# A change to a kernel

A Trainium2 kernel in Tile for eight cores. Each change is traced through the code before it is run; then its result is given, and at the end why.

## The inputs

From the reference program:

~~~python
kernel_name = 'mk_vit_tower_cls_d1_tok_img1024_r4_2f946e'
~~~

The reference program's inputs, by name, type and shape, before any split over the cores:

~~~text
x: bfloat16 [64, 3, 96, 96]
cls_tok: bfloat16 [1, 1, 256]
L0_tok_W: bfloat16 [768, 256]
L0_tok_b: bfloat16 [256]
L0_attn_norm1_w: bfloat16 [256]
L0_attn_norm1_b: bfloat16 [256]
L0_attn_wq: bfloat16 [256, 256]
L0_attn_bq: bfloat16 [256]
L0_attn_wk: bfloat16 [256, 256]
L0_attn_bk: bfloat16 [256]
L0_attn_wv: bfloat16 [256, 256]
L0_attn_bv: bfloat16 [256]
L0_attn_wg: bfloat16 [256, 256]
L0_attn_bg: bfloat16 [256]
L0_attn_wo: bfloat16 [256, 256]
L0_attn_bo: bfloat16 [256]
L0_attn_gn_w: bfloat16 [256]
L0_attn_gn_b: bfloat16 [256]
L0_attn_norm2_w: bfloat16 [256]
L0_attn_norm2_b: bfloat16 [256]
L0_attn_w_in: bfloat16 [256, 1364]
L0_attn_b_in: bfloat16 [1364]
L0_attn_w_out: bfloat16 [682, 256]
L0_attn_b_out: bfloat16 [256]
L0_ffn_gate_w: bfloat16 [64, 256]
L0_ffn_gate_bias: bfloat16 [64]
L0_ffn_eg_w: bfloat16 [64, 128, 256]
L0_ffn_eu_w: bfloat16 [64, 128, 256]
L0_ffn_ed_w: bfloat16 [64, 256, 128]
L0_ffn_sg_w: bfloat16 [256, 256]
L0_ffn_su_w: bfloat16 [256, 256]
L0_ffn_sd_w: bfloat16 [256, 256]
~~~

## The kernel

This version passes the check below. Parts that the changes do not touch are left out, as marked.

~~~python
import numpy as np
from concourse import bass, mybir
BF, F16, F32 = mybir.dt.bfloat16, mybir.dt.float16, mybir.dt.float32
ACT = mybir.ActivationFunctionType
ALU = mybir.AluOpType
AX = mybir.AxisListType
EPS = 1e-5
TILES = [(0, 111), (112, 111), (224, 74)]
FCH = [(j * 128, min(128, 682 - j * 128)) for j in range(6)]
T = 298
def input_shard_spec():
    ax = ("core_a", "core_b", "hbm")
    return {"x": (ax, None, None, None), "L0_ffn_eg_w": (ax, None, None), "L0_ffn_eu_w": (ax, None, None),
            "L0_ffn_ed_w": (ax, None, None)}
def _consts():
    import ml_dtypes
    ident = np.eye(128, dtype=np.float32)
    gamma = 1.0 - 2.0 ** (-5.0 - np.arange(16))
    tok = np.arange(111)
    img, pos = tok // 37, tok % 37
    diff = pos[None, :] - pos[:, None]
    ok = (img[None, :] == img[:, None]) & (diff >= 0)
    D = np.zeros((128, 4, 2, 2, 111), np.float32)
# ... lines 24 to 54 left out
def kernel(tc, ins, outs):
    nc = tc.nc
    out = outs[0]
    C = {k: nc.inline_tensor(v, name="cst_" + k) for k, v in _consts().items()}
    w = {k.replace("L0_attn_", "").replace("L0_ffn_", "").replace("L0_", ""): v for k, v in ins.items()}
    from contextlib import ExitStack
    ENG = mybir.EngineType
    I32 = mybir.dt.int32
    with ExitStack() as es:
        cp = es.enter_context(tc.tile_pool(name="const", bufs=1))
        sp = es.enter_context(tc.tile_pool(name="work", bufs=1))
        dp = es.enter_context(tc.tile_pool(name="dram", bufs=1, space=bass.MemoryType.DRAM))
        def load(eng, shape, src, name, dt=BF):
            t = cp.tile(shape, dt, name=name)
            eng.dma_start(out=t[:], in_=src)
            return t
        epst = cp.tile([128, 2], F32, name="epst")
        nc.vector.memset(epst[:, 0:1], EPS)
        nc.vector.memset(epst[:, 1:2], EPS * EPS)
        zero = cp.tile([128, 256], BF, name="zero")
        nc.vector.memset(zero[:], 0.0)
        xs = cp.tile([96, 3, 8, 96], BF, name="xs", tag="xs")
        xv = w["x"].rearrange("b c (g py) w -> c b g (py w)", py=8)
        blob = cp.tile([128, 698], BF, name="blob")
        tokw = cp.tile([128, 6, 256], BF, name="tokw")
        tv = w["tok_W"].rearrange("(k p) e -> p k e", p=128)
        for c in range(3):
            nc.sync.dma_start(out=xs[:, c].rearrange("p py w -> p (py w)"), in_=xv[c])
            if c == 0:
                nc.sync.dma_start(out=blob[:, 0:698], in_=C["blob"][:, :])
        nc.sync.dma_start(out=tokw[:], in_=tv)
        identb, identh = blob[:, 0:128], blob[:, 128:256].bitcast(F16)
        lists, ind = blob[0:64, 256:386], blob[0:2, 386:498]
        slotrow, iot, par = blob[0:1, 498:562], blob[0:64, 562:692].bitcast(F32), blob[:, 692:696].bitcast(F32)
        clsb = cp.tile([2, 256], BF, name="clsb")
        nc.sync.dma_start(out=clsb[0:1, :], in_=w["cls_tok"].rearrange("a b e -> (a b) e"))
        nc.sync.dma_start(out=clsb[1:2, :], in_=w["tok_b"][None, :])
        vecs = [cp.tile([32, 128], BF, name=f"vecs{a}") for a in range(2)]
        for t in vecs:
            nc.gpsimd.memset(t[:], 0.0)
        VI = {}
# ... lines 96 to 110 left out
        rows = cp.tile([1, 3, 256], BF, name="rows")
        W = {}
        wen = cp.tile([128, 8, 3, 256], BF, name="wen", tag="big")
        def load_experts(a, b):
            nc.sync.dma_start(out=wen[:, a:b, 0, :], in_=w["eg_w"][a:b].rearrange("l i h -> i l h"))
            nc.sync.dma_start(out=wen[:, a:b, 1, :], in_=w["eu_w"][a:b].rearrange("l i h -> i l h"))
            nc.sync.dma_start(out=wen[:, a:b, 2, :], in_=w["ed_w"][a:b].rearrange("l (p k) i -> p l (k i)", k=2))
        W["wv"] = load(nc.sync, [128, 2, 256], w["wv"].rearrange("(k p) e -> p k e", p=128), "wv")
        load_experts(0, 2)
        for k in ["wq", "wk", "wg"]:
            W[k] = load(nc.sync, [128, 2, 256], w[k].rearrange("(k p) e -> p k e", p=128), k)
        nc.sync.dma_start(out=rows[:, 0, :], in_=w["bv"][None, :])
        load_experts(2, 4)
        Dm = load(nc.sync, [128, 4, 444], C["D"][:, :].rearrange("p (r f) -> p r f", r=4), "Dm", F16)
        load_experts(4, 8)
        W["wo"] = load(nc.sync, [128, 2, 256], w["wo"].rearrange("(k p) e -> p k e", p=128), "wo")
        nc.sync.dma_start(out=rows[:, 1, :], in_=w["bo"][None, :])
        w_in = load(nc.sync, [128, 2, 1364], w["w_in"].rearrange("(k p) e -> p k e", p=128), "w_in")
        w_out = cp.tile([128, 6, 256], BF, name="w_out")
        nc.sync.dma_start(out=w_out[:, 0:5, :], in_=w["w_out"][0:640, :].rearrange("(k p) e -> p k e", p=128))
        nc.sync.dma_start(out=w_out[0:42, 5, :], in_=w["w_out"][640:682, :])
        nc.sync.dma_start(out=rows[:, 2, :], in_=w["b_out"][None, :])
        gw = load(nc.sync, [64, 256], w["gate_w"][:, :], "gw")
        gbias = cp.tile([128, 64], BF, name="gbias")
        nc.sync.dma_start(out=gbias[:], in_=w["gate_bias"][None, :].broadcast_to([128, 64]))
        wsn = cp.tile([128, 2, 3, 256], BF, name="wsn")
        nc.sync.dma_start(out=wsn[:, :, 0, :], in_=w["sg_w"].rearrange("(c p) h -> p c h", p=128))
        nc.sync.dma_start(out=wsn[:, :, 1, :], in_=w["su_w"].rearrange("(c p) h -> p c h", p=128))
        for c in range(2):
            nc.sync.dma_start(out=wsn[:, c, 2, :].rearrange("p (k i) -> p k i", k=2),
                              in_=w["sd_w"][:, c * 128:c * 128 + 128].rearrange("(p k) i -> p k i", k=2))
        tri = load(nc.sync, [128, 160], C["tri"][:, :], "tri", F16)
        pinned = cp.tile([1, 1], F32, name="pinned")
        onesr = cp.tile([1, 128], BF, name="onesr")
        nc.gpsimd.memset(onesr[:], 1.0)
        def pin(func, dep):
            nc.scalar.activation(pinned[:], dep, func, bias=epst[0:1, 0:1], scale=0.0)
        pin(ACT.Sqrt, epst[0:1, 0:1])
        V = lambda k, j=0: vec[VI[k] // 32][:, VI[k] % 32 + j:VI[k] % 32 + j + 1]
        with tc.tile_pool(name="psA", bufs=2, space=bass.MemoryType.PSUM) as ps, \
                tc.tile_pool(name="psS", bufs=1, space=bass.MemoryType.PSUM) as psS, \
                tc.tile_pool(name="wk", bufs=2) as wk:
            def padded(name, width=T):
                t = sp.tile([128, 2, width], F16, name=name)
                nc.gpsimd.memset(t[:, :, 111:112], 0.0)
                nc.gpsimd.memset(t[:, :, 223:224], 0.0)
                return t
            pT = sp.tile([128, 6, 8, 37], BF, name="pT")
            nc.vector.memset(pT[:, :, :, 0:1], 0.0)
            xnT, x2T, xT = padded("xnT"), padded("x2T"), padded("xT")
            sTp = [cp.tile([128, 4, 462], F16, name="sT0"), sp.tile([128, 4, 462], F16, name="sT1")]
            for t in sTp:
                nc.gpsimd.memset(t[:, :, 444:462], 0.0)
            comb = sp.tile([128, 3, 64], F16, name="comb")
            nc.gpsimd.memset(comb[:], 0.0)
            onec = cp.tile([128, 1], F16, name="onec")
            nc.gpsimd.memset(onec[:], 1.0)
            c64 = cp.tile([128, 64], F16, name="c64")
            nc.gpsimd.memset(c64[:], 64.0)
            ones64 = cp.tile([64, 64], BF, name="ones64")
            nc.gpsimd.memset(ones64[:], 1.0)
            combT = sp.tile([64, 336], F16, name="combT")
            nc.gpsimd.memset(combT[:, T:], 0.0)
            lst = sp.tile([1, 72], I32, name="lst")
            nc.gpsimd.memset(lst[:], 0)
            wsT = sp.tile([128, 2, 6, 128], BF, name="wsT")
            weT = sp.tile([128, 8, 6, 128], BF, name="weT")
            wall = dp.tile([4, 8, 2, 128, 768], BF, name="wall")
            mvs = [sp.tile([128, 3, 2], F32, name=f"mv{i}") for i in range(2)]
# ... lines 180 to 182 left out
            def rsqrt(dst, src, tmp):
                nc.vector.tensor_scalar(dst.bitcast(I32), src.bitcast(I32), -0.5, float(0x5F3759DF), op0=ALU.mult, op1=ALU.add)
                for _ in range(2):
                    nc.vector.scalar_tensor_tensor(tmp, dst, -0.5, dst, op0=ALU.mult, op1=ALU.mult)
                    nc.vector.tensor_tensor(tmp, tmp, src, op=ALU.mult)
                    nc.vector.scalar_tensor_tensor(dst, tmp, 1.5, dst, op0=ALU.add, op1=ALU.mult)
            def prep_out(wp, dst, e1):
                e1(dst[:, 0:4], wp[:, 0:4])
                e1(dst[:, 4:6].rearrange("p a f -> p (a f)").rearrange("p (h k) -> p k h", k=2), wp[:, 4:6])
            def prep_in(src, tag):
                wp = (psS if tag[0] == "S" else ps).tile([128, 6, 128], BF, tag=tag, name="wp")
                sv = src.rearrange("p a f -> p (a f)")
                for b in range(6):
                    nc.tensor.transpose(wp[:, b, :], sv[:, b * 128:b * 128 + 128], identb[:])
                return wp
            def prep(src, dst, tag, e1):
                prep_out(prep_in(src, tag), dst, e1)
# ... lines 200 to 203 left out
            def send(pc):
                cc.remote_dma_broadcast_einops(wall[pc], weT[:, 2 * pc:2 * pc + 2].rearrange("p l a f -> p l (a f)"),
                                               remote_sem=recv, repeat="R p l f -> S R l p f")
            def tr2(z, n):
                tp = [ps.tile([128, 112], F16, tag="AB"[ch], name="p" + "AB"[ch]) for ch in range(2)]
                for ch in range(2):
                    nc.tensor.transpose(tp[ch][:, :n], z[:n, ch * 128:(ch + 1) * 128], identh[0:n, 0:n])
                return tp
            def warm(k):
                for _ in range(k):
                    nc.tensor.matmul(dummy[:], zero[:, 0:128], zero[:], start=True, stop=True)
            def warm2(k):
                for j in range(k):
                    d = ps.tile([128, 256], F32, tag="AB"[j % 2], name="p" + "AB"[j % 2])
                    nc.tensor.matmul(d[:], zero[:, 0:128], zero[:], start=True, stop=True)
            def affine(tp, n, t0, dst, kw, kb):
                nc.scalar.activation(dst[:, 0, t0:t0 + n], tp[0][:, :n], ACT.Identity, bias=V(kb, 0), scale=V(kw, 0))
                nc.vector.tensor_scalar(dst[:, 1, t0:t0 + n], tp[1][:, :n], V(kw, 1), V(kb, 1), op0=ALU.mult, op1=ALU.add)
            def vec_prep(a):
                vps = ps.tile([128, 32], BF, tag="A", name="pA")
                nc.tensor.transpose(vps[:], vecs[a][:], identb[0:32, 0:32])
                vec[a] = cp.tile([128, 32], F32, name=f"vec{a}")
                vc(vec[a][:], vps[:])
            man = es2.enter_context(tc.manual_schedule(engines={ENG.PE, ENG.DVE, ENG.Activation, ENG.Pool}))
            dummy = psS.tile([128, 256], F32, tag="S3", name="dummy")
            warm(11)
            xr = sp.tile([96, 3, 6, 8, 16], BF, name="xr")
            hp = [psS.tile([128, 256], F32, tag=f"S{i}", name=f"hp{i}") for i in range(3)]
            pv = pT[:].rearrange("p k b t -> p k (b t)")
            h = [sp.tile([128, 256], F32, name=f"h{i}") for i in range(3)]
            x0 = [sp.tile([128, 256], F32, name=f"x0{i}") for i in range(3)]
            def patch_in(c):
                vc(xr[:, c], xs[:, c].rearrange("p py (gw px) -> p gw py px", px=16))
                pp = ps.tile([128, 6, 96], BF, tag="A", name="pA")
                for g in range(6):
                    nc.tensor.transpose(pp[:, g, :], xr[:, c, g].rearrange("p py px -> p (py px)"), identb[0:96, 0:96])
                return pp
            def patch_out(c, pp):
                for half in range(2):
                    dst = pT[:, c * 2 + half, :, 1:37].rearrange("p b (gh gw) -> p gw b gh", gw=6)
                    src = pp[:].rearrange("p gw (b gh ph) -> p ph gw b gh", b=8, gh=6)[:, half]
                    (vc if c == 1 else ac)(dst, src)
            def embed(i, kc):
                t0, n = TILES[i]
                nc.tensor.matmul(hp[i][:n], pv[:, kc, i * 111:i * 111 + n], tokw[:, kc, :], start=kc == 0, stop=False)
# ... lines 249 to 259 left out
            wvc = cp.tile([128, 2, 256], F16, name="wvc")
            mwv = cp.tile([128, 32], F32, name="mwv")
            bvc = cp.tile([1, 256], F16, name="bvc")
            mbv = cp.tile([1, 16], F32, name="mbv")
            wv3 = W["wv"][:].rearrange("p k (h d) -> p (k h) d", d=16)
            bv3 = rows[:, 0, :].rearrange("p (h d) -> p h d", d=16)
            nc.vector.tensor_reduce(mwv[:], wv3, AX.X, ALU.add)
            nc.vector.scalar_tensor_tensor(wvc[:].rearrange("p k (h d) -> p (k h) d", d=16), mwv[:].unsqueeze(2).broadcast_to([128, 32, 16]),
                                           -1.0 / 16, wv3, op0=ALU.mult, op1=ALU.add)
            rsx = [sp.tile([128, 1], F32, name=f"rsx{i}") for i in range(3)]
            mv1, zs, rz = [], [], []
            for i, (t0, n) in enumerate(TILES):
# ... lines 272 to 274 left out
                st = wk.tile([128, 6], F32, tag="st")
                mv = sp.tile([128, 2], F32, name=f"mvx{i}")
                r2 = sp.tile([128, 1], F32, name=f"rsz{i}")
# ... lines 278 to 283 left out
            def ln1z(i):
                n = TILES[i][1]
                nc.vector.reciprocal(rz[i][:n], rz[i][:n])
                z = wk.tile([128, 256], F16, tag="z", name="z")
                nc.vector.tensor_scalar(z[:n], hp[i][:n], mv1[i][:n, 0:1], rz[i][:n], op0=ALU.subtract, op1=ALU.mult)
                return tr2(z, n)
            dummy = psS.tile([128, 256], F32, tag="S3", name="dummy1")
            vec_prep(0)
            bkm = cp.tile([128, 2], F32, name="bkm")
            bkm0 = cp.tile([128, 2], F32, name="bkm0")
# ... lines 294 to 313 left out
            def x0f(i):
                n = TILES[i][1]
                nc.gpsimd.tensor_scalar(x0[i][:n], h[i][:n], mv1[i][:n, 0:1], rsx[i][:n], op0=ALU.subtract, op1=ALU.mult)
            x0f(0)
            qT = sp.tile([128, 2, T], F16, name="qT")
            kT = [sp.tile([128, 2, T], F16, name=f"kT{j}") for j in range(2)]
            gate = sp.tile([128, 2, T], F16, name="gate")
            gatew = sp.tile([128, 2, T], F16, name="gatew")
            gateb = sp.tile([128, 2, T], F16, name="gateb")
            def pr(wm, ch, tag):
                p = ps.tile([128, T], F32, tag=tag, name="p" + tag)
                for k in range(2):
                    nc.tensor.matmul(p[:], W[wm][:, k, ch * 128:ch * 128 + 128], xnT[:, k, :], start=k == 0, stop=k == 1)
                return p
            def vproj(i, tag, e):
                t0, n = TILES[i]
                vp = ps.tile([128, 256], F32, tag=tag, name="p" + tag)
                for k in range(2):
                    nc.tensor.matmul(vp[:n], xnT[:, k, t0:t0 + n], wvc[:, k, :], start=k == 0, stop=False)
                nc.tensor.matmul(vp[:n], onesr[:, :n], bvc[:], start=False, stop=True)
                v = sp.tile([128, 256], F16, name=f"v{i}")
                e(v[:n], vp[:n])
                return v
# ... lines 337 to 346 left out
            nc.vector.tensor_reduce(mbv[:], bv3, AX.X, ALU.add)
            nc.vector.scalar_tensor_tensor(bvc[:].rearrange("p (h d) -> p h d", d=16), mbv[:].unsqueeze(2).broadcast_to([1, 16, 16]),
                                           -1.0 / 16, bv3, op0=ALU.mult, op1=ALU.add)
            prep_out(wp1, weT[:, 1], ac)
# ... lines 351 to 369 left out
            gb32 = cp.tile([128, 64], F32, name="gb32")
# ... lines 371 to 375 left out
            def scores(i, rows):
                t0, n = TILES[i]
                for r in rows:
                    t = psS.tile([128, 4, 111], F32, tag=f"S{r}", name="sps")
                    for ch in range(2):
                        for j in range(2):
                            nc.tensor.matmul(t[:n, ch * 2 + j, :n], kT[j][r * 32:r * 32 + 32, ch, t0:t0 + n],
                                             qT[r * 32:r * 32 + 32, ch, t0:t0 + n], start=True, stop=True)
                    sps[i, r] = t
            q3 = lambda a, n: a.rearrange("p (a q) -> p a q", a=4)[:, :, :n]
            def raw(i, r):
                n = TILES[i][1]
                t = wk.tile([128, 444], F16, tag="raw", name="raw")
                ac(q3(t[:n], n), sps[i, r][:n, :, :n])
                raws[i, r] = t
            def mask(i, r):
                n = TILES[i][1]
                src = q3(raws[i, r][:n], n) if r % 2 else sps[i, r][:n, :, :n]
                nc.vector.tensor_tensor(q3(sTp[i % 2][:n, r, 0:444], n), src, q3(Dm[:n, r, :], n), op=ALU.mult)
            def av(i):
                n = TILES[i][1]
                rp = rps[i] = ps.tile([128, 256], F32, tag="B", name="pB")
                for hd in range(16):
                    ch, r, j = hd // 8, (hd % 8) // 2, hd % 2
                    c0 = (ch * 2 + j) * 111
                    nc.tensor.matmul(rp[:, hd * 16:hd * 16 + 16], sTp[i % 2][:n, r, c0:c0 + 128], vs[i][:n, hd * 16:hd * 16 + 16],
                                     start=True, stop=True)
                sq = sqs[i] = wk.tile([128, 256], F32, tag="sq", name="sq")
                nc.scalar.activation(sq[:n], rp[:n], ACT.Square, scale=0.25)
            def proj0(i):
                t0, n = TILES[i]
                ap_ = aps[i] = ps.tile([128, 256], F32, tag="A", name="pA")
                for ch in range(2):
                    nc.tensor.matmul(ap_[:n], gateb[:, ch, t0:t0 + n], W["wo"][:, ch, :], start=ch == 0, stop=False)
                nc.tensor.matmul(ap_[:n], onesr[:, :n], rows[:, 1, :], start=False, stop=False)
            def red(i):
                n = TILES[i][1]
                var = vars_[i] = wk.tile([128, 16], F32, tag="var", name="var")
                nc.vector.tensor_reduce(var[:n], sqs[i][:n].rearrange("p (h d) -> p h d", d=16), AX.X, ALU.add)
                nc.scalar.activation(var[:n], var[:n], ACT.Sqrt, bias=epst[:n, 0:1])
            def gnm(i):
                n = TILES[i][1]
                var = vars_[i]
                nc.vector.reciprocal(var[:n], var[:n])
                gn = gns[i] = wk.tile([128, 256], F16, tag="z", name="gn")
                nc.vector.tensor_tensor(gn[:n].rearrange("p (h d) -> p h d", d=16), rps[i][:n].rearrange("p (h d) -> p h d", d=16),
                                        var[:n].unsqueeze(2).broadcast_to([n, 16, 16]), op=ALU.mult)
                tps[i] = tr2(gn, n)
            def mTf(i):
                t0, n = TILES[i]
                mT = wk.tile([128, 2, 111], F16, tag="mT")
                for ch in range(2):
                    nc.vector.tensor_tensor(mT[:, ch, :n], tps[i][ch][:, :n], gatew[:, ch, t0:t0 + n], op=ALU.mult)
                ap_ = aps[i]
                for ch in range(2):
                    nc.tensor.matmul(ap_[:n], mT[:, ch, :n], W["wo"][:, ch, :], start=False, stop=ch == 1)
            def ln2a(i):
                n = TILES[i][1]
                x1 = x1s[i] = wk.tile([128, 256], F32, tag="x1", name="x1")
                nc.vector.tensor_tensor(x1[:n], aps[i][:n], x0[i][:n], op=ALU.add)
                rr[i] = sp.tile([128, 256], F32, name=f"r1{i}")
                nc.gpsimd.tensor_tensor(rr[i][:n], x1[:n], h[i][:n], op=ALU.add)
                hi[i] = sp.tile([128, 256], F16, name=f"hi{i}")
                lo[i] = sp.tile([128, 256], F16, name=f"lo{i}")
                nc.gpsimd.tensor_copy(hi[i][:n], rr[i][:n])
                nc.gpsimd.tensor_tensor(lo[i][:n], rr[i][:n], hi[i][:n], op=ALU.subtract)
                st = wk.tile([128, 6], F32, tag="st")
                mv = wk.tile([128, 2], F32, tag="mv")
                rs = wk.tile([128, 1], F32, tag="rs")
# ... lines 445 to 450 left out
            def ln2z(i, mv, rs):
                t0, n = TILES[i]
                rq = wk.tile([128, 1], F32, tag="rq", name="rq")
                nc.vector.reciprocal(rq[:n], rs[:n])
                z = wk.tile([128, 256], F16, tag="z2", name="z2")
                if i == 2:
                    nc.vector.tensor_scalar(z[:n], x1s[i][:n], mv[:n, 0:1], rq[:n], op0=ALU.subtract, op1=ALU.mult)
                else:
                    nm = wk.tile([128, 1], F32, tag="nm")
                    nc.vector.scalar_tensor_tensor(nm[:n], mv[:n, 0:1], -1.0, rq[:n], op0=ALU.mult, op1=ALU.mult)
                    nc.scalar.activation(z[:n], x1s[i][:n], ACT.Identity, bias=nm[:n], scale=rq[:n])
                return z
            def ln2t(i, z):
                tps[i] = tr2(z, TILES[i][1])
            def ln2c(i):
                t0, n = TILES[i]
                affine(tps[i], n, t0, x2T, "norm2_w", "norm2_b")
# ... lines 468 to 523 left out
            yp = [psS.tile([128, 256], F32, tag=f"S{i}", name=f"y{i}") for i in range(3)]
            def res(i):
                t0, n = TILES[i]
                nc.tensor.matmul(yp[i][:n], onesr[:, :n], rows[:, 2, :], start=True, stop=False, skip_group_check=True)
                for part in (hi, lo):
                    nc.tensor.matmul(yp[i][:n], identh[0:n, 0:n], part[i][:n], start=False, stop=False, skip_group_check=True)
# ... lines 530 to 540 left out
            gT = cp.tile([128, 2, 64], BF, name="gT")
            def ffn_down(j, f):
                fn = FCH[j][1]
                for i, (t0, n) in enumerate(TILES):
                    nc.tensor.matmul(yp[i][:n], f[:fn, t0:t0 + n], w_out[:fn, j, :], start=False, stop=j == 5, skip_group_check=True)
            fl = None
            for j, (f0, fn) in enumerate(FCH):
                up = ps.tile([128, T], F32, tag="A", name="pA")
                gp = ps.tile([128, T], F32, tag="B", name="pB")
# ... lines 550 to 553 left out
                s = wk.tile([128, T], F16, tag="s")
                nc.scalar.activation(s[:fn], up[:fn], ACT.Silu, bias=V("bu", j)[:fn])
                f = wk.tile([128, T], F16, tag="f")
# ... lines 557 to 559 left out
                if j == 1:
                    gps = psS.tile([128, 2, 64], BF, tag="S3", name="gps")
# ... lines 562 to 568 left out
            lp = psS.tile([128, 3, 64], F32, tag="S3", name="lp")
            nc.vector.memset(lp[:], 0.0)
            mv3 = [sp.tile([128, 2], F32, name=f"mvy{i}") for i in range(3)]
            rs3 = [sp.tile([128, 1], F32, name=f"rsy{i}") for i in range(3)]
            def ln3s(i):
                n = TILES[i][1]
                st = wk.tile([128, 6], F32, tag="st", name="st")
                nc.vector.bn_stats(st[:n], yp[i][:n])
                nc.vector.bn_aggr(mv3[i][:n], st[:n])
                nc.scalar.activation(rs3[i][:n], mv3[i][:n, 1:2], ACT.Sqrt, bias=epst[:n, 0:1])
            zt = [None] * 3
            def ln3z(i):
                n = TILES[i][1]
                rq = wk.tile([128, 1], F32, tag="rq", name="rq")
                nc.vector.reciprocal(rq[:n], rs3[i][:n])
                z = zt[i] = sp.tile([128, 256], F16, name=f"zt{i}")
                if i > 0:
                    nc.vector.tensor_scalar(z[:n], yp[i][:n], mv3[i][:n, 0:1], rq[:n], op0=ALU.subtract, op1=ALU.mult)
                else:
                    nm = wk.tile([128, 1], F32, tag="nm", name="nm")
                    nc.vector.scalar_tensor_tensor(nm[:n], mv3[i][:n, 0:1], -1.0, rq[:n], op0=ALU.mult, op1=ALU.mult)
                    nc.scalar.activation(z[:n], yp[i][:n], ACT.Identity, bias=nm[:n], scale=rq[:n])
                return z
            def ln3t(i, tp):
                t0, n = TILES[i]
                for ch in range(2):
                    vc(xT[:, ch, t0:t0 + n], tp[ch][:, :n])
                for ch in range(2):
                    nc.tensor.matmul(lp[:n, i, :], xT[:, ch, t0:t0 + n], gT[:, ch, :], start=ch == 0, stop=ch == 1)
            sc = sp.tile([128, 3, 64], F32, name="sc")
            gs = sp.tile([128, 3, 8], F32, name="gs")
            m8 = sp.tile([128, 3, 8], F32, name="m8")
            t8 = sp.tile([128, 3, 8], F32, name="t8")
            cw = sp.tile([128, 3, 64], F16, name="cw")
            e8 = lambda a: a.rearrange("p (g e) -> p g e", e=8)
            def route(i):
                nc.vector.scalar_tensor_tensor(sc[:, i], sc[:, i], 0.5, gb32[:], op0=ALU.mult, op1=ALU.add)
                nc.vector.tensor_reduce(gs[:, i], e8(sc[:, i]), AX.X, ALU.max)
            def route2(i):
                nc.vector.scalar_tensor_tensor(e8(sc[:, i]), gs[:, i].unsqueeze(2).broadcast_to([128, 8, 8]), m8[:, i, 3:4], e8(sc[:, i]),
                                               op0=ALU.is_ge, op1=ALU.mult)
            def tanh(i):
                nc.scalar.activation(sc[:, i], lp[:, i], ACT.Tanh, scale=0.5)
            def gu(wg):
                gp = ps.tile([128, T], F32, tag="A", name="pA")
                up = ps.tile([128, T], F32, tag="B", name="pB")
                for k in range(2):
                    nc.tensor.matmul(gp[:], wg(k), xT[:, k, 0:T], start=k == 0, stop=k == 1)
                for k in range(2):
                    nc.tensor.matmul(up[:], wg(2 + k), xT[:, k, 0:T], start=k == 0, stop=k == 1)
                s = wk.tile([128, T], F16, tag="s", name="s")
                nc.scalar.activation(s[:], gp[:], ACT.Silu)
                return s, up
            def down(m, wd, last=False):
                for i, (t0, n) in enumerate(TILES):
                    nc.tensor.matmul(yp[i][:n], m[:, t0:t0 + n], wd, start=False, stop=last, skip_group_check=True)
            def mx(i):
                nc.vector.max(m8[:, i], gs[:, i])
            def top(i):
                nc.vector.max(t8[:, i], sc[:, i])
            def sel(i):
                nc.vector.tensor_scalar(cw[:, i], sc[:, i], t8[:, i, 5:6], None, op0=ALU.is_ge)
            ln3s(0)
            ln3s(1)
            z0 = ln3z(0)
            ln3s(2)
            pin(ACT.Silu, rs3[2][0:1, 0:1])
            tp0 = tr2(z0, TILES[0][1])
            tp1 = tr2(ln3z(1), TILES[1][1])
            ln3t(0, tp0)
            tanh(0)
            z2 = ln3z(2)
            tp2 = tr2(z2, TILES[2][1])
            ln3t(1, tp1)
            tanh(1)
            route(0)
            ln3t(2, tp2)
            tanh(2)
            ms = []
            for c in range(2):
                s, up = gu(lambda b, c=c: wsT[:, c, b, :])
                upc = wk.tile([128, T], F32, tag="upc", name="upc")
                ac(upc[:], up[:])
                m = wk.tile([128, T], F16, tag="ms", name="ms")
                nc.gpsimd.tensor_tensor(m[:], upc[:], s[:], op=ALU.mult)
                ms.append(m)
            def shared(c):
                down(ms[c], wsT[:, c, 4:6, :].rearrange("p a f -> p (a f)"))
            route(1)
            mx(0)
            mx(1)
            route2(0)
            route(2)
            route2(1)
            mx(2)
            top(0)
            top(1)
            route2(2)
            sel(0)
            sel(1)
            top(2)
            sm = sp.tile([128, 3], F32, name="sm")
            nc.vector.tensor_reduce(sm[:, 0:2], t8[:, 0:2, 0:6], AX.X, ALU.add)
            sel(2)
            nc.vector.tensor_reduce(sm[:, 2:3], t8[:, 2, 0:6], AX.X, ALU.add)
            dummy = psS.tile([128, 256], F32, tag="S3", name="dummy4")
            warm(2)
            vk = psS.tile([64, 68], F32, tag="S3", name="vk")
            nc.tensor.matmul(vk[:, 0:64], onesr[:, 0:64], slotrow, start=True, stop=False)
            for i, (t0, n) in enumerate(TILES):
                nc.tensor.matmul(vk[:, 0:64], c64[:n], cw[:n, i, :], start=False, stop=i == 2)
            nc.tensor.matmul(vk[:, 64:65], slotrow, onesr[:, 0:1], start=True, stop=False)
            for i, (t0, n) in enumerate(TILES):
                nc.tensor.matmul(vk[:, 64:65], cw[:n, i, :], c64[:n, 0:1], start=False, stop=i == 2)
            nc.vector.tensor_scalar(sm[:], sm[:], 1e-8, None, op0=ALU.add)
            top8 = sp.tile([1, 8], F32, name="top8")
            topi = sp.tile([1, 8], I32, name="topi")
            lstA = sp.tile([1, 8], I32, name="lstA")
            lstR = sp.tile([1, 8], I32, name="lstR")
            vcol = sp.tile([64, 1], F32, name="vcol")
            urf = sp.tile([64, 2], F32, name="urf")
            ur = sp.tile([64, 2], BF, name="ur")
            rank = sp.tile([64, 1], F32, name="rank")
            gtm = sp.tile([64, 64], F32, name="gtm")
            nc.vector.max(top8[:], vk[0:1, 0:64])
            vc(vcol[:], vk[:, 64:65])
            vc(topi[:], top8[:])
            nc.vector.tensor_scalar(urf[:, 0:1], vcol[:], 64.0, None, op0=ALU.is_ge)
            nc.vector.tensor_scalar(lstA[:], topi[:], 63, None, op0=ALU.bitwise_and)
            nc.vector.scalar_tensor_tensor(urf[:, 1:2], vcol[:], 64.0 * 33, urf[:, 0:1], op0=ALU.is_lt, op1=ALU.mult)
            nc.vector.scalar_tensor_tensor(gtm[:], vk[:, 0:64], vcol[:], ones64[:], op0=ALU.is_gt, op1=ALU.mult, accum_out=rank[:])
            vc(ur[:], urf[:])
            shared(0)
            warm2(5)
            cq = psS.tile([64, 4], F32, tag="S3", name="cq")
            nc.tensor.matmul(cq[:, 0:2], lists[:, 64:128], ur[:], start=True, stop=True)
            oneh = sp.tile([64, 72], F16, name="oneh")
            nc.vector.reciprocal(sm[:], sm[:])
            def combf(i):
                nc.vector.scalar_tensor_tensor(comb[:, i], cw[:, i], sm[:, i:i + 1], sc[:, i], op0=ALU.mult, op1=ALU.mult)
            for i in range(3):
                combf(i)
            shared(1)
            ctp = ps.tile([64, T], F16, tag="A", name="pA")
            for i, (t0, n) in enumerate(TILES):
                m = min(112, T - t0)
                nc.tensor.transpose(ctp[:, t0:t0 + m], comb[:m, i, :], identh[0:m, 0:m])
            ac(combT[:, 0:T], ctp[:])
            warm2(7)
            t4 = sp.tile([64, 4], F32, name="t4")
            nc.vector.tensor_scalar(t4[:, 0:1], cq[:, 0:1], -1.0, None, op0=ALU.add)
            nc.vector.tensor_scalar(t4[:, 1:2], cq[:, 1:2], -1.0, -8.0, op0=ALU.mult, op1=ALU.max)
            oneh8 = sp.tile([64, 8], F16, name="oneh8")
            nc.vector.tensor_scalar(oneh8[:], iot[:, 0:8], rank[:], t4[:, 0:1], op0=ALU.add, op1=ALU.is_equal)
            nc.vector.scalar_tensor_tensor(t4[:, 2:3], t4[:, 0:1], 1.0, t4[:, 1:2], op0=ALU.add, op1=ALU.add)
            nc.vector.tensor_scalar(oneh[:, 64:72], oneh8[:], urf[:, 1:2], None, op0=ALU.mult)
            nc.vector.tensor_scalar(t4[:, 3:4], rank[:], t4[:, 2:3], None, op0=ALU.is_lt)
            vc(lst[:, 0:1], t4[0:1, 2:3])
            nc.vector.tensor_scalar(oneh[:, 0:64], iot[:, 0:64], rank[:], t4[:, 3:4], op0=ALU.is_equal, op1=ALU.mult)
            lp_ = psS.tile([1, 72], F32, tag="S3", name="lp_")
            nc.tensor.matmul(lp_[:], lists[:, 128:129], oneh[:], start=True, stop=True)
            vc(lstR[:], lp_[:, 64:72])
            vc(lst[:, 4:68], lp_[:, 0:64])
            NS, NB = 12, 6
            cbs = [sp.tile([128, T], F16, name=f"cb{j}") for j in range(NS + NB)]
            cbk = lambda k: cbs[NS + k] if k < NB else cbs[k % NS]
            combS = sp.tile([64, T], F16, name="combS")
            combD = dp.tile([64, T], F16, name="combD")
            def cb_pe(k, e):
                cbp = ps.tile([128, T], F32, tag="AB"[k % 2], name="p" + "AB"[k % 2])
                nc.tensor.matmul(cbp[:], oneh[:, k:k + 1].broadcast_to([64, 128]), combT[:, 0:T], start=True, stop=True)
                e(cbk(k)[:], cbp[:])
            c8 = sp.tile([111, 3, 8], F16, name="c8")
            sel8 = sp.tile([111, 3, 8], F16, name="sel8")
            rl8 = sp.tile([111, 3, 8], F16, name="rl8")
            P = [sp.tile([111, 8, 32], F16, name=f"P{i}") for i in range(3)]
            Pw = [sp.tile([111, 8, 32], F16, name=f"Pw{i}") for i in range(3)]
            wide = lambda a: a.unsqueeze(2).broadcast_to([111, 8, 32])
            cols = lambda a, g: a[:, 4 * g:4 * g + 4, :].rearrange("p e c -> p (e c)")
            xgs = [sp.tile([128, 2, 128], F16, name=f"xgs{g}") for g in range(2)]
            wts = [sp.tile([128, 3, 111], F16, name=f"wts{g}") for g in range(2)]
            mgs = [sp.tile([128, 128], F16, name=f"mgs{g}") for g in range(2)]
            ogs = [sp.tile([128, 256], F16, name=f"ogs{g}") for g in range(2)]
            rw = [sp.tile([128, 768], BF, name=f"rw{j}") for j in range(8)]
            def chosen():
                clp = psS.tile([111, 3, 8], F32, tag="S3", name="clp")
                for i, (t0, n) in enumerate(TILES):
                    nc.tensor.matmul(clp[:, i, :], combT[:, t0:t0 + 111], oneh[:, 64:72], start=True, stop=True)
                nc.vector.tensor_scalar(sel8[:], clp[:], 0.0, None, op0=ALU.not_equal)
                vc(c8[:], clp[:])
            def spread():
                csp = psS.tile([64, T], F32, tag="S3", name="csp")
                nc.tensor.matmul(csp[:], oneh[:, 0:64], combT[:, 0:T], start=True, stop=True)
                ac(combS[:], csp[:])
                nc.gpsimd.dma_start(out=combD[:], in_=combS[:])
            def places():
                rk8 = psS.tile([111, 3, 8], F32, tag="S3", name="rk8")
                for i in range(3):
                    for j in range(i):
                        nc.tensor.matmul(rk8[:, i, :], onec[0:111].broadcast_to([111, 111]), sel8[:, j, :], start=j == 0, stop=False)
                    nc.tensor.matmul(rk8[:, i, :], tri[0:111, 0:111], sel8[:, i, :], start=i == 0, stop=True)
                nc.vector.scalar_tensor_tensor(rl8[:], rk8[:], 1.0, sel8[:], op0=ALU.add, op1=ALU.mult)
            def picks(a, b):
                for i in range(a, b):
                    nc.vector.tensor_tensor(P[i][:], wide(rl8[:, i, :]), tri[0:111, 128:160].unsqueeze(1).broadcast_to([111, 8, 32]),
                                            op=ALU.is_equal)
            def gather(g):
                xg = ps.tile([128, 2, 128], F32, tag="AB"[g], name="p" + "AB"[g])
                for hf in range(2):
                    for i, (t0, n) in enumerate(TILES):
                        nc.tensor.matmul(xg[:, hf, :], zt[i][:n, hf * 128:hf * 128 + 128], cols(P[i][:n], g), start=i == 0, stop=i == 2)
                ac(xgs[g][:], xg[:])
            def weigh():
                for i in range(3):
                    nc.gpsimd.tensor_tensor(Pw[i][:], P[i][:], wide(c8[:, i, :]), op=ALU.mult)
            def turn(g):
                wp = psS.tile([128, 3, 112], F16, tag="S3", name="wtp")
                for i in range(3):
                    nc.tensor.transpose(wp[:, i, 0:111], cols(Pw[i], g), identh[0:111, 0:111])
                ac(wts[g][:], wp[:, :, 0:111])
            def pgu(g):
                gp = ps.tile([128, 128], F32, tag="A", name="pA")
                up = ps.tile([128, 128], F32, tag="B", name="pB")
                for o, b0 in ((gp, 0), (up, 2)):
                    for j in range(4):
                        for k in range(2):
                            nc.tensor.matmul(o[:, 32 * j:32 * j + 32], rw[4 * g + j][:, (b0 + k) * 128:(b0 + k) * 128 + 128],
                                             xgs[g][:, k, 32 * j:32 * j + 32], start=k == 0, stop=k == 1)
                s = wk.tile([128, 128], F16, tag="sg", name="sg")
                nc.scalar.activation(s[:], gp[:], ACT.Silu)
                nc.vector.tensor_tensor(mgs[g][:], up[:], s[:], op=ALU.mult)
            def pdown(g):
                op = ps.tile([128, 256], F32, tag="AB"[g], name="p" + "AB"[g])
                for j in range(4):
                    nc.tensor.matmul(op[32 * j:32 * j + 32, :], mgs[g][:, 32 * j:32 * j + 32], rw[4 * g + j][:, 512:768], start=True, stop=True)
                ac(ogs[g][:], op[:])
            def scatter(g):
                for i, (t0, n) in enumerate(TILES):
                    nc.tensor.matmul(yp[i][:n], wts[g][:, i, :n], ogs[g][:], start=False, stop=False, skip_group_check=True)
            stages = {0: [chosen], 0.5: [places],
                      1: [lambda: picks(0, 1)], 1.5: [spread, lambda: cb_pe(2, ac)],
                      2: [lambda: picks(1, 3)], 2.5: [lambda: cb_pe(3, ac)],
                      3.5: [lambda: gather(0), lambda: gather(1), weigh, lambda: cb_pe(4, ac)],
                      4.5: [lambda: cb_pe(5, ac), lambda: turn(0)],
                      5: [lambda: pgu(0)], 5.5: [lambda: turn(1)],
                      6: [lambda: pdown(0)],
                      7: [lambda: scatter(0), lambda: pgu(1)],
                      8: [lambda: pdown(1)],
                      9: [lambda: scatter(1)]}
            cb_pe(0, ac)
            cb_pe(1, ac)
            def run(a, b):
                for k in sorted(stages):
                    if a <= k < b:
                        for f in stages[k]:
                            f()
            cc.wait_inc(recv, 64, acquire=[wall[:]])
            mm = [sp.tile([128, T], F16, name=f"mm{j}") for j in range(4)]
            wsl = [sp.tile([128, 768], BF, name=f"wsl{j}") for j in range(NS)]
            wflat = wall[:].rearrange("c r l p f -> (c r l) p f")
            why = "the list holds numbers of experts, 0 to 63, and their count is 1 to 64"
            SP = [ENG.SP]
            total = nc.values_load(lst[0:1, 0:1], min_val=0, max_val=64, skip_runtime_bounds_check_because=why)
            def load_ids(src):
                return nc.values_load_multi_w_load_instructions(src, engines=SP, min_val=0, max_val=63, skip_runtime_bounds_check_because=why)[1]
            def fetch(dst, e):
                nc.sync.dma_start(out=dst[:], in_=wflat[bass.ds(e, 1)].rearrange("e p f -> (e p) f"))
            def first():
                ids = load_ids(lstA[0:1, 0:4])
                for k in range(4):
                    fetch(wsl[k], ids[k])
                ids = load_ids(lstR[0:1, 0:4])
                for k in range(4):
                    fetch(rw[k], ids[k])
                ids = load_ids(lstA[0:1, 4:8])
                for k in range(4, 6):
                    fetch(wsl[k], ids[k % 4])
                i2 = load_ids(lstR[0:1, 4:8])
                for k in range(4):
                    fetch(rw[4 + k], i2[k])
                return ids
            def chunk(k0, n, ids):
                ks = range(k0, k0 + n)
                if k0 == 0:
                    ids = first()
                for k in ks:
                    if k >= 6:
                        if k % 4 == 0 or ids is None:
                            ids = load_ids(lst[0:1, 4 + k - k % 4:8 + k - k % 4])
                        fetch(wsl[k % NS], ids[k % 4])
                for k in ks:
                    if k >= NB:
                        nc.sync.dma_start(out=cbk(k)[:], in_=combD[k:k + 1, :].broadcast_to([128, T]))
                for k in ks:
                    run(k, k + 0.5)
                    s, up = gu(lambda b: wsl[k % NS][:, b * 128:b * 128 + 128])
                    run(k + 0.5, k + 1)
                    uc = wk.tile([128, T], F16, tag="uc", name="uc")
                    nc.vector.tensor_tensor(uc[:], s[:], cbk(k)[:], op=ALU.mult)
                    if k >= LAG:
                        down(mm[(k - LAG) % 4], wsl[(k - LAG) % NS][:, 512:768])
                    nc.vector.tensor_tensor(mm[k % 4][:], up[:], uc[:], op=ALU.mult)
                return ids
            LAG = 3
            def end(k1):
                run(k1, 10)
                for k in range(max(k1 - LAG, 0), k1):
                    down(mm[k % 4], wsl[k % NS][:, 512:768], last=k == k1 - 1)
                for i, (t0, n) in enumerate(TILES):
                    (ac if i == 1 else vc)(fin[i][:n], yp[i][:n])
            def nest(k0, n, ids):
                ids = chunk(k0, n, ids)
                k1 = k0 + n
                with tc.If(total <= k1 + 1) as cmp:
                    with tc.If(total <= k1) as even:
                        end(k1)
                    with even.Else():
                        chunk(k1, 1, ids)
                        end(k1 + 1)
                with cmp.Else():
                    if k1 == 62:
                        chunk(k1, 2, ids)
                        end(64)
                    else:
                        nest(k1, 2, ids)
            fin = [sp.tile([128, 256], BF, name=f"fin{i}") for i in range(3)]
            nest(0, 2, None)
            es2.close()
        every = [cp.tile([128, 8, 256], BF, name=f"every{i}") for i in range(3)]
        ov = out.rearrange("(r i) n d -> (i n) r d", r=8)
        PIECES = [(0, 0, 74), (0, 74, 37), (1, 0, 37), (1, 37, 74), (2, 0, 74)]
        with tc.collective(replica_groups=[list(range(8))], shared_outs=[e[:] for e in every], sems=len(PIECES)) as c2:
            for q, (i, a, m) in enumerate(PIECES):
                c2.remote_dma_broadcast_einops(every[i][a:a + m], fin[i][a:a + m], remote_sem=c2.sems[q], repeat="R p f -> S p R f")
            for q, (i, a, m) in enumerate(PIECES):
                c2.wait_inc(c2.sems[q], 16, acquire=[every[i][a:a + m]])
        for q, (i, a, m) in enumerate(PIECES):
            (nc.sync, nc.scalar)[q % 2].dma_start(out=ov[i * 111 + a:i * 111 + a + m], in_=every[i][a:a + m])
~~~

## The check

Each version is built for the chip and then run in the instruction-level simulator with its race detector on. The run must end, and the outputs must be finite and agree with the reference within bounds. A version can fail by a data race, a semaphore race, a deadlock, NaN or inf, wrong values, a read of memory that it has not written, or a refusal by the build. The simulator fills memory that was never written with NaN and refuses most reads of bytes that still belong to an earlier tile. Tile gives a tile its slot at its first write; tiles of one tag take their slots in the order in which the code first writes them, while other ready work may be reordered; a deadlock over slots is found when the kernel is built. The race detector takes semaphore waits and drains, with what follows from them, as order. Queue order serves between TensorE's matmuls and transposes, except in the row-tile case below; on another engine it does not order a compute instruction's write after an earlier compute instruction's read, whatever the distance. It also counts as data races, when nothing orders them, two engines on one PSUM bank and 32-partition quadrant, reads included; two matmuls from different row tiles of one tiling mode into one bank and quadrant; and two Pool instructions in which different Q7 cores both read or both write the same 16 partitions, the cores being counted from each operand's start partition. A wait on an engine's compute instruction covers its earlier compute instructions. Most reads of SBUF or PSUM bytes last written under another tensor's name are refused, padding included.

## Change 1, to the kernel above

~~~diff
--- before.py
+++ after.py
@@ -823,6 +823,7 @@
                         for f in stages[k]:
                             f()
             cc.wait_inc(recv, 64, acquire=[wall[:]])
+            FIRST = 10
             mm = [sp.tile([128, T], F16, name=f"mm{j}") for j in range(4)]
             wsl = [sp.tile([128, 768], BF, name=f"wsl{j}") for j in range(NS)]
             wflat = wall[:].rearrange("c r l p f -> (c r l) p f")
@@ -865,14 +866,13 @@
                     run(k + 0.5, k + 1)
                     uc = wk.tile([128, T], F16, tag="uc", name="uc")
                     nc.vector.tensor_tensor(uc[:], s[:], cbk(k)[:], op=ALU.mult)
-                    if k >= LAG:
-                        down(mm[(k - LAG) % 4], wsl[(k - LAG) % NS][:, 512:768])
+                    if k >= 2 and k != FIRST - 1:
+                        j = k - 2 if k < FIRST else k - 3
+                        down(mm[j % 4], wsl[j % NS][:, 512:768])
                     nc.vector.tensor_tensor(mm[k % 4][:], up[:], uc[:], op=ALU.mult)
                 return ids
-            LAG = 3
             def end(k1):
-                run(k1, 10)
-                for k in range(max(k1 - LAG, 0), k1):
+                for k in range(k1 - 3, k1):
                     down(mm[k % 4], wsl[k % NS][:, 512:768], last=k == k1 - 1)
                 for i, (t0, n) in enumerate(TILES):
                     (ac if i == 1 else vc)(fin[i][:n], yp[i][:n])
@@ -892,7 +892,7 @@
                     else:
                         nest(k1, 2, ids)
             fin = [sp.tile([128, 256], BF, name=f"fin{i}") for i in range(3)]
-            nest(0, 2, None)
+            nest(0, FIRST, None)
             es2.close()
         every = [cp.tile([128, 8, 256], BF, name=f"every{i}") for i in range(3)]
         ov = out.rearrange("(r i) n d -> (i n) r d", r=8)
~~~

### Trace

1. Hunks in order.
 - `FIRST = 10` is a new Python constant.
 - In `chunk`, `down` now runs for `k >= 2` except `k == 9`, taking expert `k-2` below 10 and `k-3` from 10 on. It touches `mm[j % 4]`, `wsl[j % NS]` and `yp`.
 - `end` loses `run(k1, 10)` and always takes the last three experts.
 - `nest(0, 2, None)` becomes `nest(0, FIRST, None)`, so the first chunk covers k = 0..9 with no `If` inside.

2. Is each expert's `down` done exactly once?
 - k=2 does 0, k=3 does 1, and so on to k=8, which does 6; k=9 does none.
 - `end(10)` then does 7, 8, 9.
 - If the chain goes on, k=10 does 7 and `end(11)` does 8, 9, 10.
 - k=11 does 8 and `end(12)` does 9, 10, 11.
 - At the tail, k=63 does 60 and `end(64)` does 61, 62, 63.
 The set is complete, and `last=k == k1 - 1` falls on the last one.

3. Is an `mm` buffer overwritten before its `down`?
 - At k=4, `mm[0]` is written after `down` of 2; expert 0 went at k=2.
 - At k=9, `mm[1]` held 5, consumed at k=7.
 - At k=10, `mm[2]` held 6, consumed at k=8.
 - At k=11, `mm[3]` held 7, consumed at k=10.
 - At k=12, `mm[0]` held 8, consumed at k=11.
 Every consumer is traced ahead of the overwrite, so Tile inserts the wait. For `wsl`, k=0..9 use ten of twelve slots and k=12 reuses slot 0, whose expert was done at k=2.

4. Do all stages still run without `run(k1, 10)`? The loop calls `run(k, k + 0.5)` and `run(k + 0.5, k + 1)` for k=0..9. Together they cover keys 0 to 9, `scatter(1)` at 9 included. In `end(10)` the old call would have covered an empty range, so its removal loses nothing.

5. Do experts past the count matter, now that ten always run? `oneh[:, 0:64]` is multiplied by `t4[:, 3:4]`, the test rank below count. Beyond the count its columns are zero, so the combine row is zero and the id in `lst`, which k=8 and 9 take, is 0, a legal index. `cb_pe` also uses `oneh[:, k:k + 1]`. Such experts add zero provided their combine row is really the computed one.

6. Ids: `first()` returns the registers of `lstA[0:1, 4:8]`; k=6 and 7 take `ids[2]` and `ids[3]`. At k=8 the remainder is 0, so `lst[0:1, 12:16]` is loaded; k=9 takes `ids[1]`. The nested chunk at 10 gets `ids[2]`, then `ids[3]`. Indices agree.

7. Where do combine rows for k=6..9 come from? `chunk` has three loops in sequence. The second issues, for `k >= NB` (NB = 6):
 `nc.sync.dma_start(out=cbk(k)[:], in_=combD[k:k + 1, :].broadcast_to([128, T]))`.
 The only printed writer of `combD` is in `spread`:
 `nc.gpsimd.dma_start(out=combD[:], in_=combS[:])`.
 `spread` is in `stages[1.5]`, called by `run(1.5, 2)` at k=1 of the third loop.
 Before the change, chunk(0,2) ran that third loop to k=1, so `spread` was traced well before chunk(6,2) issued its reads.
 Now chunk(0,10) holds k=6,7,8,9 in its own second loop, entirely ahead of its third loop. Four reads of `combD` rows 6..9 therefore precede the only write in the trace.

8. Could something put the write first anyway? Tile derives dependencies from trace order. Read then write is a WAR edge: the Pool DMA in `spread` must wait for the SP reads, and the reads wait for no write. The `manual_schedule` does not turn this around. `combD` comes from `dp`, with no earlier initialisation shown, and its first write lies after the reads. The rows read hold no data of this tile.

9. What follows downstream: `cbk(6)`..`cbk(9)` are `cbs[6]`..`cbs[9]`, and `tensor_tensor(uc, s, cbk(k))` would carry unwritten NaN into `mm`, then `yp`, then `fin`. The read comes before that NaN reaches an output. A build-time complaint about an unallocated tile is possible, but the fault is the same read.

10. Weighing: the lag bookkeeping, slots, stages and ids hold. The one certain fault, on every schedule, is the read of `combD` rows 6..9 before `spread` writes them. The forecast is a refused read of never-written memory, with NaN spreading or a build refusal as the less likely first symptom.

Verdict before the run: it reads memory that it has not written, or goes out of bounds (chance of passing: 4 in 100).

### Result

The version produced NaN or inf.

~~~text
concourse.bass_interp.WorkerFailure: Worker process crashed during simulation: 1 (exit code 1), 2 (exit code 1), 3 (exit code 1), 4 (exit code 1), 5 (exit code 1), 6 (exit code 1), 7 (exit code 1), 8 (exit code 1)
Worker 1 raised bass_rust.NonfiniteError: combD_1141 has 38144 nan elements, 100%
(The other workers' errors are in this exception's `raised`, and on stderr.)
~~~

## Trying a fix

Step 7 found this. `combD_1141` is the DRAM tile `combD`; 38144 = 128 × 298, one row broadcast to `cbk(k)`, read by each of the eight workers. The reads must be traced after `spread`, so each moves into the stage loop; `cb_pe` rows already precede their uses.

~~~diff
--- before.py
+++ after.py
@@ -861,5 +861,4 @@
                     if k >= NB:
                         nc.sync.dma_start(out=cbk(k)[:], in_=combD[k:k + 1, :].broadcast_to([128, T]))
-                for k in ks:
                     run(k, k + 0.5)
                     s, up = gu(lambda b: wsl[k % NS][:, b * 128:b * 128 + 128])
~~~

The first row read from `combD` is now traced at k=6, after `spread` at k=1, so Tile makes the four reads wait for the write. Tiles and slots stay the same, and the queue has no circular wait. What remains is a second fault hidden by the first: experts past the count, or the larger first block with its id registers. The printed lines give neither a reason to fail, so passing is likely. Chance of passing: 86 in 100.

The patched version passed the check.

The run confirms that the four reads in the first chunk now follow the write; the patched version was not run on a chip. The patch cures the fault by restoring the data dependency, and keeps `FIRST = 10` and the new lag. It gives up the separate load loop in later chunks too, where the order was already right. Issuing the four reads after `run(k + 0.5, k + 1)` at k=1 would place them earlier in the trace.

## Why change 1 failed

Tile derives a wait from the order in which accesses are traced: a read traced ahead of the only write gets no wait for it, and the write must wait for the read. Before the change, chunks of two put the first such read in `chunk(6, 2)` or, in the arm for an odd count, in `chunk(6, 1)`. Both are traced after `chunk(0, 2)`, which runs `spread`.

The result on a chip would likely be wrong too (not run): experts 6 to 9 would be scaled in `uc` by whatever the DRAM buffer held before.

The trace in hindsight. The cause was reached: step 7 decided it, and the patched version bears it out. Step 10 places the first symptom rightly, at the read of `combD`. The verdict missed only the class: the check counts this read, of the DRAM tile `combD` in `F16`, as NaN or inf, not as a read of memory that was not written; the NaN it found is the simulator's fill. The `NonfiniteError` names the `combD` data itself, before any spreading, and the build went through, which also settles step 9's doubt about a build-time complaint. The schedules in steps 2, 3, 4 and 6 hold. Step 8's remark that `manual_schedule` "does not turn this around" rested on no printed account of that call; the result agrees with it.

To carry over. When a chunk is widened so that several trips share one body, check whether a load loop issued ahead of the compute loop now precedes the write, made by an early trip, of the buffer it reads.
